# A change to a kernel

A Trainium2 kernel in Tile. Each change is traced through the code before it is run; then its result is given, and at the end why.

## The inputs

The reference program's inputs, by name, type and shape:

~~~text
x: float32 [8, 2048, 128]
adj: int32 [2048, 2048]
L0_gnn_W: float32 [128, 128]
L0_gnn_a: float32 [256, 1]
L0_gnn_node_weights: float32 [2048]
L0_gnn_node_bias: float32 [2048]
L0_gnn_ln_gamma: float32 [128]
L0_gnn_ln_beta: float32 [128]
L1_gnn_W_q: float32 [128, 128]
L1_gnn_W_k: float32 [128, 128]
L1_gnn_W_v: float32 [128, 128]
L1_gnn_W_o: float32 [128, 128]
L1_gnn_b_o: float32 [128]
L2_gnn_W_self: float32 [128, 128]
L2_gnn_b_self: float32 [128]
L2_gnn_W_neigh: float32 [128, 128]
L2_gnn_b_neigh: float32 [128]
L3_gnn_W: float32 [128, 128]
L3_gnn_a: float32 [256, 1]
~~~

## The kernel

This version passes the check below. Parts that the changes do not touch are left out, as marked.

~~~python
import math
from contextlib import ExitStack
import concourse.bass as bass
import concourse.tile as tile
from concourse import mybir
from concourse.masks import make_identity
from concourse._compat import with_exitstack
F32 = mybir.dt.float32
BF16 = mybir.dt.bfloat16
FP8 = mybir.dt.float8e4
I8 = mybir.dt.int8
I32 = mybir.dt.int32
AF = mybir.ActivationFunctionType
ALU = mybir.AluOpType
AX = mybir.AxisListType
P = 128
# ... lines 17 to 19 left out
HIGHEST = 3.0e38
UP = float(2.0**80)
# ... lines 22 to 47 left out
):
    nc = tc.nc
    B, N, F = x.shape
    T = N // P
    G = T // 4
# ... lines 53 to 55 left out
    const = pool("const", 1)
# ... lines 57 to 59 left out
    ep = pool("ep", 4)
    tp = pool("tp", 2)
    op = pool("op", 1)
    mp = pool("mp", 4)
    mg = pool("mg", 2)
    mtp = pool("mtp", 3)
    bp = pool("bp", 1)
    h0p = pool("h0p", 1)
    sp2 = pool("sp2", 1)
    hp3 = pool("hp3", 4)
# ... lines 70 to 80 left out
    count = [0]
    def new(pool_, tag, s, shape, dt=F32):
        count[0] += 1
        return pool_.tile(list(shape), dt, tag=tag, name=f"{s}_{count[0]}")
    def small(s, shape, dt=F32):
        return new(sl if s.startswith("ln_") else sm, s, s, shape, dt)
    unread = []
    held = [0]
    def psum(s, shape=(P, 4, P), dt=F32, n=1):
        while held[0] + len(unread) + n > 3:
            unread.pop(0)[0]()
        ts = [new(ps2, "ps2", s, shape, dt) for _ in range(n)]
        return ts[0] if n == 1 else ts
    def later(f):
        unread.append([f])
        return unread[-1]
    def settle(item=None):
        for u in [u for u in unread if item is None or u is item]:
# ... lines 99 to 111 left out
    def load_x(b):
        ts = []
        for g in range(G):
            t = new(xp, "x", "x", (P, 4, F))
            nc.sync.dma_start(out=t, in_=x_chunk(b, g))
            ts.append(t)
        xs[b].extend(ts)
    ident = const.tile([P, P], F32, name="ident")
    make_identity(nc, ident)
    ident_bf = const.tile([P, P], BF16, name="ident_bf")
    nc.vector.tensor_copy(ident_bf, ident)
    stack = const.tile([P, HD], F32, name="stack")
    nc.vector.tensor_reduce(
        stack, ident.rearrange("p (g d) -> p d g", g=4), AX.X, ALU.add
    )
    neg_half = const.tile([P, T], F32, name="neg_half")
    nc.gpsimd.memset(neg_half, -0.5)
    def load_w(name, ap):
        t = const.tile([P, P], F32, name=name)
        nc.scalar.dma_start(out=t, in_=ap)
        return t
    def load_row(name, ap):
# ... lines 134 to 140 stand in the diff
    wo = load_w("wo", W_o)
# ... lines 142 to 159 stand in the diff
    nc.vector.tensor_copy(cols, pcol)
    nw1 = const.tile([P, T], F32, name="nw1")
    nc.vector.tensor_scalar(nw1, cols[:, 0:T], 1.0, None, ALU.add)
    nb = cols[:, T : 2 * T]
# ... lines 164 to 176 stand in the diff
    mg_all = [
        dr.tile([P, T, n * P], FP8, tag=f"mg{k}", name=f"mg_all{k}")
        for k, (_, n) in enumerate(GROUPS)
    ]
    dv_all = dr.tile([T, P], F32, tag="dv", name="dv_all")
    hb_all = [dr.tile([P, 4, P], F32, tag=f"hb{g}", name=f"hb_all{g}") for g in range(G)]
# ... lines 183 to 192 stand in the diff
                self.add(weight * max(len(fns) / len(stages), 0.5), *fns)
        @property
        def weight(self):
            return sum(w for w, _ in self)
    def run(steps):
        for _, fns in steps:
            settle()
            for f in fns:
                f()
        settle()
    def merged(a, b, share=1.0):
        out = Steps()
        wa, wb = a.weight, b.weight
        done = 0.0
        k = 0
        for w, fns in a:
            out.add(w, *fns)
            done += w
            gone = sum(v for v, _ in b[:k])
            while k < len(b) and gone / wb < done / wa / share:
                out.add(*((b[k][0],) + tuple(b[k][1])))
                gone += b[k][0]
                k += 1
        for w, fns in b[k:]:
            out.add(w, *fns)
        return out
    def norm_stages(src, dst, relu=False):
        st = {}
        def stats(g):
            s = small("ln_s", (P, 4, 6))
            mv = small("ln_mv", (P, 4, 2))
            t = src(g)
            for k in range(4):
                nc.vector.bn_stats(s[:, k, :], t[:, k, :])
            for k in range(4):
                nc.vector.bn_aggr(mv[:, k, :], s[:, k, :])
            ve = small("ln_ve", (P, 4))
            nc.vector.tensor_scalar(ve, mv[:, :, 1], EPS, None, ALU.add)
            st[g] = (mv, ve)
        def root(g):
            mv, ve = st[g]
            r = small("ln_r", (P, 4))
            nc.gpsimd.tensor_tensor(r, ve, neg_half[:, 0:4], ALU.pow)
            st[g] = (mv, r)
        def apply(g):
            mv, r = st.pop(g)
            t, d = src(g), dst(g)
            for k in range(4):
                nc.vector.tensor_scalar(
                    d[:, k, :], t[:, k, :], mv[:, k, 0:1], r[:, k : k + 1],
                    ALU.subtract, ALU.mult,
                )
        def shift(g):
            mv, r = st[g]
            m = small("ln_m", (P, 4))
            nc.vector.scalar_tensor_tensor(m, mv[:, :, 0], -1.0, r, ALU.mult, ALU.mult)
            st[g] = (m, r)
        def apply_relu(g):
            m, r = st.pop(g)
            t, d = src(g), dst(g)
            for k in range(4):
                nc.scalar.activation(
                    d[:, k, :], t[:, k, :], AF.Relu, bias=m[:, k : k + 1], scale=r[:, k : k + 1]
                )
        return [stats, root, shift, apply_relu] if relu else [stats, root, apply]
    def turn(src, dst, func=AF.Copy, to=None):
        pt = psum("ptr")
        for k in range(4):
            nc.tensor.transpose(pt[:, k, :], src[:, k, 0:P], ident)
        def read():
            nc.scalar.activation(dst, flat(pt), func)
            if to is not None:
                nc.sync.dma_start(out=to, in_=dst)
        later(read)
    def rows_times(srcT, w, name):
        pt = psum(name)
        for k in range(4):
            nc.tensor.matmul(pt[:, k, :], srcT[:, k * P : (k + 1) * P], w, start=True, stop=True)
        return pt
    def along_free(col, dst):
        n = col.shape[1]
        pt = psum("prow", (n, P))
        nc.tensor.transpose(pt, col, ident)
        def read():
            row = small("row", (T, P))[0:n, :]
            nc.vector.tensor_copy(row, pt)
            d = new(dr2, "rowd", "rowd", (T, P))
            nc.sync.dma_start(out=d[0:n, :], in_=row)
            nc.sync.dma_start(
                out=dst, in_=d[0:n, :].rearrange("t p -> (t p)").partition_broadcast(P)
            )
        later(read)
    def gat_scores(st, g, hT, a12):
        if g == 0:
            st["s1"] = small("s1", (P, T))
            st["s2"] = small("s2", (P, T))
            st["s2a"] = small("s2a", (P, T))
            st["s2n"] = small("s2n", (P, T))
        c = slice(4 * g, 4 * g + 4)
        pc = psum("psc", (P, 4, 2))
        for k in range(4):
            nc.tensor.matmul(pc[:, k, :], hT[:, k * P : (k + 1) * P], a12, start=True, stop=True)
        def read():
            nc.vector.tensor_copy(st["s1"][:, c], pc[:, :, 0])
            nc.vector.tensor_copy(st["s2"][:, c], pc[:, :, 1])
            nc.vector.tensor_scalar(st["s2a"][:, c], st["s2"][:, c], ALPHA, None, ALU.mult)
            nc.vector.tensor_scalar(st["s2n"][:, c], st["s2"][:, c], -1.0 / UP, None, ALU.mult)
        later(read)
# ... lines 301 to 311 stand in the diff
        )
    def gat_loop(st, finish, maxima):
        steps = Steps()
        gr = {}
        def fetch(k):
            i0, n = GROUPS[k]
            gr[k] = {"mt": [], "e": {}}
        def fetch_mask(k, half):
            i0, n = GROUPS[k]
            t = new(mtp, "mt", "mg", (P, 8, n * P), FP8)
            nc.sync.dma_start(out=t, in_=mg_all[k][:, half * 8 : half * 8 + 8, :])
            gr[k]["mt"].append(t)
        def maximum(k, q):
            i0, n = GROUPS[k]
            if maxima and q < n:
                gat_maximum(st, i0 + q)
        def shifts(k):
            i0, n = GROUPS[k]
            s1 = st["s1"][:, i0 : i0 + n]
            u = small("gu", (P, 3))[:, 0:n]
            nc.vector.tensor_tensor(u, s1, st["mn"][:, i0 : i0 + n], ALU.subtract)
            m = small("gm", (P, 3))[:, 0:n]
            nc.vector.scalar_tensor_tensor(m, u, ALPHA, u, ALU.mult, ALU.max)
            cab = small("cab", (P, 6))[:, 0 : 2 * n]
            nc.vector.tensor_tensor(cab[:, 0:n], s1, m, ALU.subtract)
            nc.vector.scalar_tensor_tensor(
                cab[:, n : 2 * n], s1, ALPHA, m, ALU.mult, ALU.subtract
            )
            gr[k]["cab"] = cab
        def spread(k):
            n = GROUPS[k][1]
            t = new(abp, "ab", "ab", (P, 2 * n * P))
            along_free(gr[k]["cab"], t)
            gr[k]["a"], gr[k]["b"] = t[:, 0 : n * P], t[:, n * P : 2 * n * P]
        def ahead(k):
            if k >= len(GROUPS):
# ... lines 348 to 396 left out
        def ended(k, jp):
            if jp != T // 2 - 1:
                return
            i0, n = GROUPS[k]
# ... lines 401 to 408 left out
        for fns in ahead(0):
            steps.add(2.0, *fns)
        items = []
        for k in range(len(GROUPS)):
            items += [(k, jp) for jp in range(T // 2)] + [None]
        stages = [low, high, exps, masked, product, ended, closed]
        nxt = []
        for step in range(len(items) + len(stages) - 1):
            fns = []
            if step < len(items) and items[step]:
                k, jp = items[step]
                if jp == 0:
                    nxt = ahead(k + 1)
                if 0 < jp <= len(nxt):
                    fns += nxt[jp - 1]
            for s in reversed(range(len(stages))):
                if 0 <= step - s < len(items) and items[step - s]:
                    fns.append(lambda f=stages[s], a=items[step - s]: f(*a))
            steps.add(2.6, *fns)
        return steps
    def layer0_ahead(b):
        st, h, hT, h2T = {}, {}, {}, {}
        def load(g):
            h[g] = new(hp3, "h", "h", (P, 4, P))
            nc.sync.dma_start(out=h[g], in_=x_chunk(b, g))
        def weigh(g):
            for k in range(4):
                t = 4 * g + k
                nc.gpsimd.tensor_scalar(
                    h[g][:, k, :], h[g][:, k, :], nw1[:, t : t + 1], nb[:, t : t + 1],
                    ALU.mult, ALU.add,
                )
        def turned(g):
            hT[g] = chunk("h0T")
            turn(h.pop(g), hT[g])
        def project(g):
            if g == 0:
                st["haug"] = new(h0p, "h0", "haug", (P, T, P + 1))
                nc.gpsimd.memset(st["haug"][:, :, P : P + 1], 1.0)
            pt = rows_times(hT.pop(g), w0, "ph")
            later(lambda: nc.scalar.copy(st["haug"][:, 4 * g : 4 * g + 4, 0:P], pt))
        def hv(g):
            return st["haug"][:, 4 * g : 4 * g + 4, 0:P]
        def scale(g):
            nc.gpsimd.tensor_tensor(hv(g), hv(g), bc_mid(gam, 4), ALU.mult)
        def shift(g):
            nc.gpsimd.tensor_tensor(hv(g), hv(g), bc_mid(bet, 4), ALU.add)
        def turned2(g):
            h2T[g] = chunk("h0nT")
# ... lines 458 to 464 stand in the diff
            + norm_stages(hv, hv)
            + [scale, shift, turned2, lambda g: gat_scores(st, g, h2T.pop(g), a12_0)],
            1.0,
        )
        return st, steps
    def layer0_maxima(st):
        steps = Steps()
        st["mn"] = None
        for it in range(T):
            steps.add(1.0, lambda it=it: gat_maximum(st, it))
        return steps
    def layer0_loop(b, st, maxima=False):
        xb = xs[b]
        def finish(i0, n, acc, rec):
            hq = new(hpp, "hp", "hp", (P, 3, P))
            ex = new(hpp, "ex", "ex", (P, 3, P))
            for q in range(n):
                nc.vector.scalar_tensor_tensor(
                    hq[:, q, :], acc[:, q, 0:P], rec[:, q : q + 1], st["haug"][:, i0 + q, 0:P],
                    ALU.mult, ALU.add,
                )
            nc.scalar.activation(ex[:, 0:n, :], hq[:, 0:n, :], AF.Exp)
            def add():
                for q in range(n):
                    xg = xb[(i0 + q) // 4][:, (i0 + q) % 4, :]
                    nc.vector.scalar_tensor_tensor(xg, ex[:, q, :], 1.0, xg, ALU.min, ALU.add)
# ... lines 491 to 497 stand in the diff
        qd = [new(dr2, f"qd{g}", "qd", (P, 512)) for g in range(G)]
        kd = [new(dr2, f"kd{g}", "kd", (P, 512)) for g in range(G)]
        vd = [new(dr2, f"vd{g}", "vd", (NH, P, 4, HD)) for g in range(G)]
        attn[b] = (qd, kd, vd)
        ready[b] = 0
        def hdst(g):
            if g not in h:
                h[g] = new(hp3, "h", "h", (P, 4, P))
            return h[g]
        def turned(g):
            hT[g] = chunk("h1T")
            turn(h.pop(g), hT[g], AF.Relu)
            nc.gpsimd.tensor_tensor(xb[g], xb[g], bc_mid(bo1, 4), ALU.add)
        def project(g):
            pq = psum("pq", (P, 512))
            nc.tensor.matmul(pq, wq, hT[g], start=True, stop=True)
            def read_q():
                qs = chunk("qs")
                nc.scalar.activation(qs, pq, AF.Copy, scale=-1.0 / (math.sqrt(HD) * UP))
                nc.sync.dma_start(out=qd[g], in_=qs)
            later(read_q)
            pk = psum("pk", (P, 512))
            nc.tensor.matmul(pk, wk, hT[g], start=True, stop=True)
            def read_k():
                kc = chunk("kc")
                nc.scalar.copy(kc, pk)
                nc.sync.dma_start(out=kd[g], in_=kc)
            later(read_k)
        def project_v(g):
            pv = rows_times(hT.pop(g), wv, "pv")
            def read_v():
                vc = chunk("vc")
                nc.scalar.copy(
                    vc.rearrange("p (h k d) -> p h k d", h=NH, k=4),
                    pv.rearrange("p k (h d) -> p h k d", h=NH),
                )
                nc.sync.dma_start(
                    out=vd[g].rearrange("h p k d -> p h (k d)"),
                    in_=vc.rearrange("p (h c) -> p h c", h=NH),
# ... lines 537 to 549 stand in the diff
        hd = [new(dr2, f"hd{g}", "hd", (P, 512)) for g in range(G)]
        def hdst(g):
            if g not in h:
                h[g] = new(hp3, "h", "h", (P, 4, P))
            return h[g]
        def part0(g):
            if g == 0:
                st["hm"] = new(bp, "big", "hm", (P, T, 3, P), BF16)
# ... lines 558 to 560 left out
        def rest0(g):
            nc.vector.scalar_tensor_tensor(
                h[g], h[g], 0.0, st["hm"][:, 4 * g : 4 * g + 4, 0, :], ALU.max, ALU.subtract
            )
        def part1(g):
            nc.scalar.copy(st["hm"][:, 4 * g : 4 * g + 4, 1, :], h[g])
        def rest1(g):
            nc.vector.tensor_tensor(
                st["hm"][:, 4 * g : 4 * g + 4, 2, :], h[g],
# ... lines 570 to 581 stand in the diff
            st["mt", g, half] = t
        def gather(g, q):
            if q == 0:
                st["pa"] = new(psg, "g", "pagg", (P, 512))
            for j in range(2 * q, 2 * q + 2):
                for s in range(3):
# ... lines 588 to 595 left out
        def mean(g):
            dv = chunk("dv")
            nc.sync.dma_start(
                out=dv,
                in_=dv_all[4 * g : 4 * g + 4, :].rearrange("t p -> (t p)").partition_broadcast(P),
            )
            st["hT"] = chunk("h2T")
            nc.sync.dma_start(out=st["hT"], in_=hd[g])
            st["ag"] = chunk("agT")
            nc.vector.tensor_tensor(st["ag"], st["pa"], dv, ALU.mult)
        def combine(g):
            pt = psum("pn")
            for k in range(4):
                c = slice(k * P, (k + 1) * P)
                nc.tensor.matmul(pt[:, k, :], st["hT"][:, c], wself, start=True, stop=False)
                nc.tensor.matmul(pt[:, k, :], st["ag"][:, c], wneigh, start=False, stop=True)
            hb = chunk("hb")
            nc.sync.dma_start(out=hb, in_=flat(hb_all[g]))
            def read():
                y = chunk("y")
                nc.vector.tensor_tensor(y, flat(pt), hb, ALU.add)
                xg = flat(xb[g])
                nc.vector.scalar_tensor_tensor(xg, y, 0.0, xg, ALU.max, ALU.add)
            later(read)
        agg = Steps()
        agg.add(0.3, lambda: fetch(0, 0))
        for g in range(G):
            for q in range(8):
                fns = []
                if q == 1:
                    fns.append(lambda g=g: fetch(g, 1))
                if q == 4 and g + 1 < G:
                    fns.append(lambda g=g: fetch(g + 1, 0))
                if q == 2 and g:
                    fns.append(lambda g=g: combine(g - 1))
                fns.append(lambda g=g, q=q: gather(g, q))
# ... lines 632 to 639 stand in the diff
            if g not in h:
                h[g] = new(hp3, "h", "h", (P, 4, P))
            return h[g]
        def turned(g):
            hT[g] = chunk("h3T")
# ... lines 645 to 662 stand in the diff
                xg = xb[it // 4][:, it % 4, :]
                nc.vector.scalar_tensor_tensor(
                    xg, acc[:, q, 0:P], rec[:, q : q + 1], xg, ALU.mult, ALU.add
                )
                if it % 4 == 3:
                    g = it // 4
                    nc.sync.dma_start(
                        out=out[b, g * 512 : (g + 1) * 512, :].rearrange("(t p) f -> p t f", p=P),
# ... lines 671 to 677 stand in the diff
        assert ready[b] == G
        qd, kd, vd = attn[b]
        r = slice(hh * HD, (hh + 1) * HD)
        k = new(kp, "ks", "ks", (P, 512))
        v = new(kp, "vv", "vv", (P, T, HD))
        for g in range(G):
# ... lines 684 to 686 left out
    def queries(b, ib, hh):
        t = new(qp, "qr", "qr", (P, 256))
        src = attn[b][0][ib // 2][hh * HD : (hh + 1) * HD, (ib % 2) * 256 : (ib % 2) * 256 + 256]
# ... lines 690 to 692 left out
    def mask_rows(b, it):
        t = new(mp, "pm", "pm", (P, N), I8)
        nc.sync.dma_start(out=t, in_=pm_all[it])
        masks[b, it] = t
    def scores(blk, t):
        b, hh = blk["b"], blk["hh"]
        blk["sc"] = psum("sc", (P, 1024), n=2)
        held[0] += 2
        for g in range(4):
            r = slice(g * HD, (g + 1) * HD)
# ... lines 703 to 709 left out
    def masked_scores(blk, t):
        b = blk["b"]
        e = new(ep, "e", "e", (P, N))
        pm = masks[b, 2 * blk["ib"] + t]
        mh = small("amh", (P, 2))
# ... lines 715 to 720 left out
        nc.vector.tensor_tensor(blk["mn"][:, t : t + 1], mh[:, 0:1], mh[:, 1:2], ALU.min)
        blk["e"].append(e)
    def exponentials(blk, t):
        nc.scalar.activation(
            blk["e"][t], blk["e"][t], AF.Exp, scale=-1.0, bias=blk["mn"][:, t : t + 1],
            accum_out=blk["ao"]["sum"][:, t, blk["hh"] : blk["hh"] + 1],
        )
    def turned(blk, w):
        pt = psum("pt", (P, 4, 2, P))
# ... lines 730 to 735 left out
    def copied(blk, w):
        eT = new(tp, "eT", "eT", (P, 4, 256))
# ... lines 738 to 754 left out
    def finished(blk):
        pair, ib, b, ao = blk["pair"], blk["ib"], blk["b"], blk["ao"]
        p = blk["hh"] // 2
        def copy():
            ao[p] = new(op, f"oT{p}", "oT", (P, 512))
            nc.scalar.copy(ao[p], flat(pair["acc"]))
            if p == 1:
                ao["rec"] = new(op, "rec", "rec", (P, 2, P))
                inv = small("ainv", (P, 2, NH))
                nc.vector.reciprocal(inv, ao["sum"])
                nc.vector.tensor_copy(
                    ao["rec"].rearrange("p t (h d) -> p t h d", h=NH),
                    inv.unsqueeze(3).to_broadcast([P, 2, NH, HD]),
                )
        def gather():
            ao["ps"] = psum("po", (P, 2, 256))
            for h in range(NH):
                nc.tensor.matmul(
                    ao["ps"][h * HD : (h + 1) * HD, 0, :],
                    stack,
                    ao[h // 2][:, (h % 2) * 256 : (h % 2) * 256 + 256],
# ... lines 776 to 778 left out
            for t in range(2):
                nc.tensor.transpose(
                    ao["ps"][:, 1, t * P : (t + 1) * P],
                    ao["rec"][:, t, :],
                    ident,
                )
            ao["weigh"] = later(weighed)
        def inverses():
            if "rT" not in ao:
                ao["rT"] = new(op, "rT", "rT", (P, 256))
                nc.scalar.copy(ao["rT"], ao["ps"][:, 1, :])
        def weighed():
            inverses()
            ao["T"] = new(op, "aoT", "aoT", (P, 256))
            nc.vector.tensor_tensor(ao["T"], ao["ps"][:, 0, :], ao["rT"], ALU.mult)
        def back():
            pw = psum("pwo", (P, 2, P))
            for t in range(2):
                nc.tensor.matmul(
                    pw[:, t, :], ao["T"][:, t * P : (t + 1) * P], wo, start=True, stop=True
# ... lines 799 to 805 stand in the diff
            return [wait, copy]
        return [
            wait, copy, wait, gather, inverses, lambda: settle(ao["weigh"]), wait, back, wait,
            lambda: settle(ao["last"]),
        ]
    blocks = [(b, ib, hh) for b in range(B) for ib in range(N // 256) for hh in range(NH)]
    SUB = 12
    state = {"exp": None, "old": None, "older": None, "ahead": None, "pair": None, "ao": None}
    def block_steps(n):
        blk = {"e": [], "eT": {}}
        def begin():
            if n < len(blocks):
                b, ib, hh = blocks[n]
                blk.update(b=b, ib=ib, hh=hh)
                if n == 0:
                    for t in range(2):
                        mask_rows(0, t)
                    heads(0, 0)
                    state["ahead"] = queries(b, ib, hh)
                blk["q"] = state["ahead"]
                blk["mn"] = small("amn", (P, 2))
                if hh % 2 == 0:
                    state["pair"] = {}
                blk["pair"] = state["pair"]
                if hh == 0:
                    state["ao"] = {"sum": small("asum", (P, 2, NH))}
                blk["ao"] = state["ao"]
            else:
                blk["none"] = True
            state["new"] = blk
        def prefetch():
            if n + 1 < len(blocks):
                b, ib, hh = blocks[n + 1]
                if (b, hh) not in ks_t:
                    heads(b, hh)
                state["ahead"] = queries(b, ib, hh)
                if hh in (2, 3) and (ib < N // 256 - 1 or b + 1 < B):
                    b2, i2 = (b, ib + 1) if ib < N // 256 - 1 else (b + 1, 0)
                    mask_rows(b2, 2 * i2 + hh - 2)
        def real(k):
            return state[k] is not None and "none" not in state[k]
        def sub(t, s):
            def go():
                if t == 0 and s == 0:
                    begin()
# ... lines 851 to 864 left out
                if s in (3, 4) and real("old"):
                    turned(old, 2 * t + s - 3)
                if s in (4, 5) and real("old"):
                    copied(old, 2 * t + s - 4)
                if s == 2 and t == 0:
                    prefetch()
                    if real("older") and older["hh"] % 2 == 1:
                        pending.extend(finished(older))
                if pending:
                    pending.pop(0)()
                if t == 1 and s == 5:
                    state["older"], state["old"] = old, blk
# ... lines 877 to 938 stand in the diff
                lo, hi = max(i0, 4 * g), min(i0 + n, 4 * g + 4)
                if lo < hi:
                    nc.sync.dma_start(
                        out=mt_all[g][:, :, (lo - 4 * g) * P : (hi - 4 * g) * P],
                        in_=mg_all[k][:, :, (lo - i0) * P : (hi - i0) * P],
                    )
    ENGINES = {
        mybir.EngineType.PE,
        mybir.EngineType.DVE,
        mybir.EngineType.Activation,
        mybir.EngineType.Pool,
# ... lines 950 to 964 stand in the diff
        per = SUB * NH * (N // 256)
        LAG = 2 * SUB + 14
        pos = [0]
        def work(side, end):
            first = pos[0]
            side = [
                (w / len(fns), f, k == 0) for w, fns in side for k, f in enumerate(fns)
            ]
            total, done, k = sum(w for w, _, _ in side), 0.0, 0
            def one(w, f, first):
                if first:
                    settle()
                f()
                return w
            while pos[0] < end:
                mains[pos[0]]()
                pos[0] += 1
                want = total * (pos[0] - first) / (end - first)
                while k < len(side) and done <= want:
                    done += one(*side[k])
                    k += 1
            for item in side[k:]:
                one(*item)
            settle()
        sts = {}
        for b in range(B):
# ... lines 991 to 997 stand in the diff
                sts[1], pre = layer0_ahead(1)
                side.extend(pre)
                side.add(0.0, regroup)
            if b + 1 < B:
                xs[b + 1] = []
                side.insert(0 if b else len(side), (0.0, [lambda b=b: gat_rows(sts[b + 1])]))
                top = layer0_maxima(sts[b + 1])
                side.extend(merged(agg, top) if agg else top)
# ... lines 1006 to 1012 stand in the diff
                if loop3:
                    side.extend(merged(loop3, tail, 0.7))
                else:
# ... lines 1016 to 1035 stand in the diff
    "L0_gnn_W",
    "L0_gnn_a",
    "L0_gnn_node_weights",
    "L0_gnn_node_bias",
    "L0_gnn_ln_gamma",
    "L0_gnn_ln_beta",
    "L1_gnn_W_q",
# ... lines 1043 to 1054 left out
def kernel(**inputs):
# ... lines 1056 to 1062 left out
    for name in _INS:
        a = _np.ascontiguousarray(inputs[name])
        arrays[f"in_{name}_dram"] = a
        args.append(
            nc.dram_tensor(
# ... lines 1068 to 1070 left out
    for i, (shape, dtype) in enumerate(_OUTS):
        dt = _mybir.dt.from_np(_np.dtype(dtype))
        args.append(nc.dram_tensor(f"out_{i}_dram", shape, dt, kind="ExternalOutput").ap())
# ... lines 1074 to 1078 left out
~~~

## The check

Each version is built for the chip and then run in the instruction-level simulator with its race detector on. The run must end, and the outputs must be finite and agree with the reference within bounds. A version can fail by a data race, a semaphore race, a deadlock, NaN or inf, wrong values, a read of memory that it has not written, or a refusal by the build. The simulator fills memory that was never written with NaN and refuses most reads of bytes that still belong to an earlier tile. Tile gives a tile its slot at its first write; tiles of one tag take their slots in the order in which the code first writes them, while other ready work may be reordered; a deadlock over slots is found when the kernel is built.

## Change 1, to the kernel above

~~~diff
--- before.py
+++ after.py
@@ -134,7 +134,15 @@
         t = const.tile([P, P], F32, name=name)
         nc.scalar.dma_start(out=t, in_=ap.partition_broadcast(P))
         return t
+    NR = 2 * T + 4
+    rows = const.tile([NR, P], F32, name="rows")
+    nc.scalar.dma_start(out=rows[0:T], in_=node_w.rearrange("(t p) -> t p", p=P))
+    nc.scalar.dma_start(out=rows[T : 2 * T], in_=node_b.rearrange("(t p) -> t p", p=P))
+    nc.scalar.dma_start(out=rows[2 * T : 2 * T + 2], in_=a0.rearrange("(c f) o -> c (f o)", c=2))
+    nc.scalar.dma_start(out=rows[2 * T + 2 : NR], in_=a3.rearrange("(c f) o -> c (f o)", c=2))
     w0 = load_w("w0", W0)
+    gam = load_row("gam", ln_g)
+    bet = load_row("bet", ln_b)
     wq = load_w("wq", W_q)
     wk = load_w("wk", W_k)
     wv = load_w("wv", W_v)
@@ -142,18 +150,9 @@
     wself = load_w("wself", W_self)
     wneigh = load_w("wneigh", W_neigh)
     w3 = load_w("w3", W3)
-    gam = load_row("gam", ln_g)
-    bet = load_row("bet", ln_b)
     bo1 = load_row("bo1", b_o)
     bself = load_row("bself", b_self)
     bneigh = load_row("bneigh", b_neigh)
-    nc.vector.tensor_scalar(bo1, bo1, -1.0, None, ALU.add)
-    NR = 2 * T + 4
-    rows = const.tile([NR, P], F32, name="rows")
-    nc.scalar.dma_start(out=rows[0:T], in_=node_w.rearrange("(t p) -> t p", p=P))
-    nc.scalar.dma_start(out=rows[T : 2 * T], in_=node_b.rearrange("(t p) -> t p", p=P))
-    nc.scalar.dma_start(out=rows[2 * T : 2 * T + 2], in_=a0.rearrange("(c f) o -> c (f o)", c=2))
-    nc.scalar.dma_start(out=rows[2 * T + 2 : NR], in_=a3.rearrange("(c f) o -> c (f o)", c=2))
     cols = const.tile([P, NR], F32, name="cols")
     pcol = psum("pcol", (P, NR))
     nc.tensor.transpose(pcol, rows, ident[:NR, :NR])
@@ -164,13 +163,15 @@
     a12_0 = cols[:, 2 * T : 2 * T + 2]
     a12_3 = cols[:, 2 * T + 2 : NR]
     w3T = const.tile([P, P], F32, name="w3T")
-    pw3 = psum("pw3", (P, P))
-    nc.tensor.transpose(pw3, w3, ident)
-    nc.vector.tensor_copy(w3T, pw3)
     wa3 = const.tile([P, 2], F32, name="wa3")
-    pwa = psum("pwa", (P, 2))
-    nc.tensor.matmul(pwa, w3, a12_3, start=True, stop=True)
-    nc.vector.tensor_copy(wa3, pwa)
+    def late_constants():
+        nc.vector.tensor_scalar(bo1, bo1, -1.0, None, ALU.add)
+        pw3 = psum("pw3", (P, P))
+        nc.tensor.transpose(pw3, w3, ident)
+        nc.vector.tensor_copy(w3T, pw3)
+        pwa = psum("pwa", (P, 2))
+        nc.tensor.matmul(pwa, w3, a12_3, start=True, stop=True)
+        nc.vector.tensor_copy(wa3, pwa)
     GROUPS = [(0, 3), (3, 3), (6, 3), (9, 3), (12, 2), (14, 2)]
     pm_all = [dr.tile([P, N], I8, tag=f"pm{it}", name=f"pm_all{it}") for it in range(T)]
     mt_all = [dr.tile([P, T, 512], FP8, tag=f"mt{g}", name=f"mt_all{g}") for g in range(G)]
@@ -183,10 +184,11 @@
     class Steps(list):
         def add(self, weight, *fns):
             self.append((weight, fns))
-        def skewed(self, n, stages, weight):
+        def skewed(self, items, stages, weight):
+            n = len(items)
             for step in range(n + len(stages) - 1):
                 fns = [
-                    (lambda f=stages[s], i=step - s: f(i))
+                    (lambda f=stages[s], i=items[step - s]: f(i))
                     for s in reversed(range(len(stages)))
                     if 0 <= step - s < n
                 ]
@@ -301,11 +303,12 @@
     def gat_rows(st):
         st["s2b"] = new(sp2, "s2b", "s2b", (P, N))
         along_free(st["s2n"], st["s2b"])
-    def gat_maximum(st, it):
+    def gat_maximum(st, it, pm=None):
         if st.get("mn") is None:
             st["mn"] = small("mn", (P, T))
-        pm = new(mg, "pm", "pmg", (P, N), I8)
-        nc.sync.dma_start(out=pm, in_=pm_all[it])
+        if pm is None:
+            pm = new(mg, "pm", "pmg", (P, N), I8)
+            nc.sync.dma_start(out=pm, in_=pm_all[it])
         dump = new(op, "dump", "dump", (P, N), BF16)
         nc.vector.tensor_tensor_reduce(
             dump, st["s2b"], pm, UP, HIGHEST, ALU.add, ALU.min, st["mn"][:, it : it + 1]
@@ -458,7 +461,7 @@
             turn(hv(g), h2T[g])
         steps = Steps()
         steps.skewed(
-            G,
+            range(G),
             [load]
             + norm_stages(lambda g: h[g], lambda g: h[g], relu=True)
             + [weigh, turned, project]
@@ -491,7 +494,7 @@
                     nc.vector.scalar_tensor_tensor(xg, hq[:, q, :], 0.0, xg, ALU.max, ALU.add)
             return [add]
         return gat_loop(st, finish, maxima)
-    attn, ready = {}, {}
+    attn, ready, summed = {}, {}, []
     def before_attention(b):
         xb = xs[b]
         h, hT = {}, {}
@@ -537,13 +540,13 @@
                 )
                 ready[b] += 1
             later(read_v)
-        steps = Steps()
-        steps.skewed(
-            G,
-            norm_stages(lambda g: xb[g], hdst) + [turned, project, project_v],
-            1.0,
-        )
-        return steps
+        def some(gs):
+            steps = Steps()
+            steps.skewed(
+                gs, norm_stages(lambda g: xb[g], hdst) + [turned, project, project_v], 1.0
+            )
+            return steps
+        return some
     def layer2(b):
         xb = xs[b]
         st, h = {}, {}
@@ -570,12 +573,16 @@
                 st["hm"][:, 4 * g : 4 * g + 4, 1, :], ALU.subtract,
             )
             del h[g]
-        steps = Steps()
-        steps.skewed(
-            G,
-            norm_stages(lambda g: xb[g], hdst) + [part0, rest0, part1, rest1],
-            4.0,
-        )
+        def some(gs):
+            def begin(g):
+                assert summed.count((b, g)) == 2
+            steps = Steps()
+            steps.skewed(
+                gs,
+                [begin] + norm_stages(lambda g: xb[g], hdst) + [part0, rest0, part1, rest1],
+                4.0,
+            )
+            return steps
         def fetch(g, half):
             t = new(mtp, "mt", "mt", (P, 8, 512), FP8)
             nc.sync.dma_start(out=t, in_=mt_all[g][:, half * 8 : half * 8 + 8, :])
@@ -632,8 +639,8 @@
                 agg.add(0.3, *fns)
             agg.add(0.3, lambda g=g: mean(g))
         agg.add(1.0, lambda: combine(G - 1))
-        return steps, agg
-    def layer3(b):
+        return some, agg
+    def layer3(b, last=False):
         xb = xs[b]
         st, h, hT = {}, {}, {}
         def hdst(g):
@@ -645,18 +652,45 @@
             turn(h.pop(g), hT[g], AF.Relu)
         def project(g):
             if g == 0:
-                st["haug"] = new(bp, "big", "haug", (P, T, P + 1))
+                st["haug"] = new(*((h0p, "h0") if last else (bp, "big")), "haug", (P, T, P + 1))
                 nc.gpsimd.memset(st["haug"][:, :, P : P + 1], 1.0)
             pt = rows_times(hT[g], w3T, "ph3")
             later(lambda: nc.scalar.copy(st["haug"][:, 4 * g : 4 * g + 4, 0:P], pt))
+        def score(g):
+            gat_scores(st, g, hT.pop(g), wa3)
+        def fetch(g):
+            st["pm", g] = new(ep, "e", "pmq", (P, T, 512), I8)
+            for it in range(T):
+                nc.sync.dma_start(
+                    out=st["pm", g][:, it, :], in_=pm_all[it][:, g * 512 : (g + 1) * 512]
+                )
+        def rows(g):
+            if g == 0:
+                st["s2b"] = new(sp2, "s2b", "s2b", (P, N))
+                st["mnq"] = small("mnq", (P, T, G))
+            c = slice(g * 512, (g + 1) * 512)
+            along_free(st["s2n"][:, 4 * g : 4 * g + 4], st["s2b"][:, c])
+        def maxima(g, q):
+            for it in range(4 * q, 4 * q + 4):
+                dump = new(op, "dump", "dump", (P, 512), BF16)
+                nc.vector.tensor_tensor_reduce(
+                    dump, st["s2b"][:, g * 512 : (g + 1) * 512], st["pm", g][:, it, :],
+                    UP, HIGHEST, ALU.add, ALU.min, st["mnq"][:, it, g : g + 1],
+                )
+        def least(g):
+            if g == G - 1:
+                st["mn"] = small("mn", (P, T))
+                nc.vector.tensor_reduce(st["mn"], st["mnq"], AX.X, ALU.min)
+        stages = norm_stages(lambda g: xb[g], hdst) + [turned, project, score]
         pre = Steps()
-        pre.skewed(
-            G,
-            norm_stages(lambda g: xb[g], hdst)
-            + [turned, project, lambda g: gat_scores(st, g, hT.pop(g), wa3)],
-            1.0,
-        )
-        pre.add(1.0, lambda: gat_rows(st))
+        if last:
+            stages = [fetch] + stages + [rows] + [
+                lambda g, q=q: maxima(g, q) for q in range(4)
+            ] + [least]
+            pre = [[(1.0, [lambda f=f, g=g: f(g)]) for f in stages] for g in range(G)]
+        else:
+            pre.skewed(range(G), stages, 1.0)
+            pre.add(1.0, lambda: gat_rows(st))
         def finish(i0, n, acc, rec):
             for q in range(n):
                 it = i0 + q
@@ -671,7 +705,7 @@
                         in_=xb[g],
                     )
             return []
-        return pre, gat_loop(st, finish, True)
+        return pre, gat_loop(st, finish, not last)
     pending = []
     ks_t, vv_t, masks = {}, {}, {}
     def heads(b, hh):
@@ -799,7 +833,10 @@
                 )
             k = 2 * (ib % 2)
             xg = xs[b][ib // 2][:, k : k + 2, :]
-            ao["last"] = later(lambda: nc.vector.tensor_tensor(xg, pw, xg, ALU.add))
+            def add():
+                nc.vector.tensor_tensor(xg, pw, xg, ALU.add)
+                summed.append((b, ib // 2))
+            ao["last"] = later(add)
         def wait():
             pass
         if p == 0:
@@ -877,62 +914,56 @@
             return go
         return [sub(t, s) for t in range(2) for s in range(6)]
     nsum = const.tile([P, T], F32, name="nsum")
-    def mask_steps():
-        steps = Steps()
-        st = {}
-        def one(it):
-            at = new(ep, "e", "adj", (P, N), I32)
-            nc.sync.dma_start(out=at, in_=adj[it * P : (it + 1) * P, :])
-            nb01 = new(op, "dump", "nb01", (P, N), BF16)
-            nc.vector.tensor_scalar(nb01, at, 0.0, None, ALU.is_gt)
-            pmt = new(mp, "pm", "pmt", (P, N), I8)
-            nc.scalar.activation(
-                pmt, nb01, AF.Copy, scale=-64.0, bias=64.0, accum_out=nsum[:, it : it + 1]
-            )
-            nc.sync.dma_start(out=pm_all[it], in_=pmt)
-            gk = next(k for k, (i, n) in enumerate(GROUPS) if i <= it < i + n)
-            i0, n = GROUPS[gk]
-            if it == i0:
-                st["m"] = new(ep, "e", "mst", (P, T, n * P), FP8)
-            c = (it - i0) * P
-            for g in range(T // 8):
-                pt = psum("pmask", (P, 8, P), BF16)
-                for k in range(8):
-                    jt = g * 8 + k
-                    nc.tensor.transpose(pt[:, k, :], nb01[:, jt * P : (jt + 1) * P], ident_bf)
-                dst = st["m"][:, g * 8 : (g + 1) * 8, c : c + P]
-                if g == 0:
-                    nc.vector.tensor_copy(dst, pt, saturate=False)
-                else:
-                    nc.scalar.copy(dst, pt, saturate=False)
-            if it == i0 + n - 1:
-                nc.sync.dma_start(out=mg_all[gk], in_=st["m"])
-        for it in range(T):
-            steps.add(5.0, lambda it=it: one(it))
-        def degrees():
-            cnt = const.tile([P, T], F32, name="cnt")
-            nc.vector.tensor_scalar(cnt, nsum, -1.0 / 64.0, float(N), ALU.mult, ALU.add)
-            has = const.tile([P, T], F32, name="has")
-            nc.vector.tensor_scalar(has, cnt, 0.0, None, ALU.is_gt)
-            deg = const.tile([P, T], F32, name="deg")
-            nc.vector.tensor_scalar(deg, cnt, 1.0, None, ALU.max)
-            dinv = const.tile([P, T], F32, name="dinv")
-            nc.vector.reciprocal(dinv, deg)
-            pt = psum("pdv", (T, P))
-            nc.tensor.transpose(pt, dinv, ident)
-            row = small("row", (T, P))
-            nc.vector.tensor_copy(row, pt)
-            nc.sync.dma_start(out=dv_all, in_=row)
-            for g in range(G):
-                hb = new(hp3, "h", "hbs", (P, 4, P))
-                for k in range(4):
-                    nc.vector.scalar_tensor_tensor(
-                        hb[:, k, :], bneigh, has[:, 4 * g + k : 4 * g + k + 1], bself,
-                        ALU.mult, ALU.add,
-                    )
-                nc.sync.dma_start(out=hb_all[g], in_=hb)
-        steps.add(5.0, degrees)
-        return steps
+    nb01, pmt, mst = {}, {}, {}
+    def mask_turned(it):
+        at = new(ep, "e", "adj", (P, N), I32)
+        nc.sync.dma_start(out=at, in_=adj[it * P : (it + 1) * P, :])
+        nb01[it] = new(tp, "eT", "nb01", (P, N), BF16)
+        nc.vector.tensor_scalar(nb01[it], at, 0.0, None, ALU.is_gt)
+        gk = next(k for k, (i, n) in enumerate(GROUPS) if i <= it < i + n)
+        i0, n = GROUPS[gk]
+        if it == i0:
+            mst[gk] = new(ep, "e", "mst", (P, T, n * P), FP8)
+        c = (it - i0) * P
+        for g in range(T // 8):
+            pt = psum("pmask", (P, 8, P), BF16)
+            for k in range(8):
+                jt = g * 8 + k
+                nc.tensor.transpose(pt[:, k, :], nb01[it][:, jt * P : (jt + 1) * P], ident_bf)
+            def read(g=g, pt=pt):
+                nc.scalar.copy(mst[gk][:, g * 8 : (g + 1) * 8, c : c + P], pt, saturate=False)
+                if g == 1 and it == i0 + n - 1:
+                    nc.sync.dma_start(out=mg_all[gk], in_=mst[gk])
+            later(read)
+    def mask_raised(it):
+        pmt[it] = new(mp, "pm", "pmt", (P, N), I8)
+        nc.scalar.activation(
+            pmt[it], nb01.pop(it), AF.Copy, scale=-64.0, bias=64.0,
+            accum_out=nsum[:, it : it + 1],
+        )
+        nc.sync.dma_start(out=pm_all[it], in_=pmt[it])
+    def degrees():
+        cnt = const.tile([P, T], F32, name="cnt")
+        nc.vector.tensor_scalar(cnt, nsum, -1.0 / 64.0, float(N), ALU.mult, ALU.add)
+        has = const.tile([P, T], F32, name="has")
+        nc.vector.tensor_scalar(has, cnt, 0.0, None, ALU.is_gt)
+        deg = const.tile([P, T], F32, name="deg")
+        nc.vector.tensor_scalar(deg, cnt, 1.0, None, ALU.max)
+        dinv = const.tile([P, T], F32, name="dinv")
+        nc.vector.reciprocal(dinv, deg)
+        pt = psum("pdv", (T, P))
+        nc.tensor.transpose(pt, dinv, ident)
+        row = small("row", (T, P))
+        nc.vector.tensor_copy(row, pt)
+        nc.sync.dma_start(out=dv_all, in_=row)
+        for g in range(G):
+            hb = new(hp3, "h", "hbs", (P, 4, P))
+            for k in range(4):
+                nc.vector.scalar_tensor_tensor(
+                    hb[:, k, :], bneigh, has[:, 4 * g + k : 4 * g + k + 1], bself,
+                    ALU.mult, ALU.add,
+                )
+            nc.sync.dma_start(out=hb_all[g], in_=hb)
     def regroup():
         for k, (i0, n) in enumerate(GROUPS):
             for g in range(G):
@@ -950,15 +981,53 @@
     }
     with tc.manual_schedule(engines=ENGINES):
         st0, pre = layer0_ahead(0)
+        first = Steps()
+        def mask(it):
+            first.add(0.0, lambda: mask_turned(it))
+            first.add(0.0, lambda: mask_raised(it))
+        for k, step in enumerate(pre):
+            first.append(step)
+            if k in (4, 8, 12, 16):
+                mask((k - 4) // 4)
+        first.add(0.0, lambda: gat_rows(st0))
         xs[0] = []
+        first.add(0.0, lambda: mask_turned(4))
+        first.add(0.0, late_constants)
+        for it in range(6):
+            first.add(0.0, lambda it=it: gat_maximum(st0, it, pmt.pop(it)))
+            if it == 0:
+                first.add(0.0, lambda: mask_raised(4))
+            if it == 1:
+                mask(5)
+        run(first)
         load_x(0)
-        masks_all = mask_steps()
-        early, late = Steps(masks_all[:10]), Steps(masks_all[10:])
-        rest = merged(early, pre)
-        rest.add(1.0, lambda: gat_rows(st0))
-        rest.extend(merged(layer0_loop(0, st0, True), late, 0.35))
-        rest.extend(before_attention(0))
-        run(rest)
+        loop = layer0_loop(0, st0)
+        quarters = [before_attention(0)]
+        beside = {}
+        def put(at, *fns):
+            for k, f in enumerate(fns):
+                beside.setdefault(at + k, []).append(f)
+        start = len(loop) - 9 * len(GROUPS) - 6
+        for it in range(6, T):
+            k, q = ((it - 6) // 3, (it - 6) % 3) if it < 12 else (2 + (it - 12) // 2, it % 2)
+            put(
+                start + 9 * k + 3 * q,
+                lambda it=it: mask_turned(it),
+                lambda it=it: mask_raised(it),
+                lambda it=it: gat_maximum(st0, it, pmt.pop(it)),
+            )
+        put(start + 9 * 4, degrees)
+        queue = []
+        for k, step in enumerate(loop):
+            run([step])
+            if k in beside:
+                run([(0.0, beside[k])])
+            for g, group in enumerate((1, 2, 3, 5)):
+                if k == start + 9 * group + 13:
+                    queue.extend(quarters[0]([g]))
+            if queue:
+                run([queue.pop(0)])
+        run(queue)
         mains = []
         for n in range(len(blocks) + 2):
             mains.extend(block_steps(n))
@@ -991,7 +1060,7 @@
             side = Steps()
             if b >= 1:
                 pre2, agg = layer2(b - 1)
-                side.extend(pre2)
+                side.extend(pre2(range(G)))
                 pre3, loop3 = layer3(b - 1)
             else:
                 agg = pre3 = loop3 = None
@@ -1006,7 +1075,7 @@
                 side.add(0.0, lambda b=b: load_x(b + 1))
                 loop0 = layer0_loop(b + 1, sts[b + 1])
                 side.extend(merged(loop0, pre3, 0.85) if pre3 else loop0)
-                tail = before_attention(b + 1)
+                tail = before_attention(b + 1)(range(G))
                 if 0 < b < B - 2:
                     sts[b + 2], pre0 = layer0_ahead(b + 2)
                     tail.extend(pre0)
@@ -1016,20 +1085,26 @@
                     side.extend(tail)
             else:
                 side.extend(agg + pre3 + loop3)
+                pre2, agg = layer2(B - 1)
+                side.extend(pre2(range(G - 1)))
             if b == 0:
                 work(side, per - SUB - 2)
                 sts[2], side = layer0_ahead(2)
             work(side, (b + 1) * per + LAG if b + 1 < B else len(mains))
         assert not pending
-        pre2, agg = layer2(B - 1)
-        pre3, loop3 = layer3(B - 1)
-        rest = Steps(pre2)
-        ahead = list(pre3)
+        pre3, loop3 = layer3(B - 1, True)
+        ahead, queue = list(pre2([G - 1])), []
+        rest = Steps()
         for k, step in enumerate(agg):
+            if ahead:
+                rest.append(ahead.pop(0))
             rest.append(step)
-            if k > 13 and k % 9 == 5:
-                rest.append(ahead.pop(0))
-        run(rest + ahead + loop3)
+            if queue:
+                rest.append(queue.pop(0))
+            if k > 9 and k % 9 == 3:
+                queue.extend(pre3[k // 9 - 1])
+        assert not ahead
+        run(rest + queue + pre3[G - 1] + loop3)
 _INS = [
     "x",
     "adj",
~~~

### Trace

1. The hunks, in order.
- Constants: `rows`, `gam` and `bet` load earlier. The `bo1` decrement, `w3T` and `wa3` move into `late_constants()`.
- `skewed` takes a list of items. `gat_maximum` may take a ready `pm`.
- `before_attention` and `layer2` return `some(gs)`. `summed` is a build-time list that `begin` asserts on.
- `layer3(last)`: `haug` in `h0`, `pmq` in `ep` tag `e`, `mnq`, and per-quarter `s2b` and minima.
- Masks: `mask_turned`, `mask_raised` and `degrees`; `nb01` moves from `dump` to `tp` tag `eT`.
- Prologue: `first`, `beside`, `queue`. End: part of `pre2` moves into the last `work`, and the tail is interleaved anew.

2. Are the moved constants written before they are read? `cols` still follows `rows`, and `w0`, `gam` and `bet` precede `layer0_ahead`. `late_constants` runs inside `first`. `bo1` is first read in `turned` of `before_attention`, and `w3T` and `wa3` in layer 3, all later. Its two PSUM tiles are copied at once by VectorE. Closed.

3. Are there enough steps in `pre` for the masks? The stages are load 1, relu norm 4, weigh/turned/project 3, norm 3, and four more: 15. With 4 items that gives 18 steps, 0..17. `k in (4, 8, 12, 16)` therefore emits masks 0..3.

4. Can the `mp` tag `pm`, 4 slots, jam? `pmt` 0..3 fill it. Then `gat_maximum(0)` reads `pmt[0]`, and only afterwards `mask_raised(4)` writes the fifth tile; `gat_maximum(1)` precedes `mask(5)`. Every reader of the oldest tile, its store included, is issued before the slot is wanted. In the loop each tile is consumed two steps after `mask_turned`. No cycle follows.

5. `nb01`: 2048 bf16 is 4096 bytes, and `eT` `(P, 4, 256)` fp32 is 4096 too. Two slots serve; `nb01[it]` is read by the transposes and then by `mask_raised(it)`, before the next `mask_turned`. `mst` is 16·384 = 6144 bytes in an 8192-byte `e` slot. Its first write is in the deferred `read`. Does it come after the next `adj`? `run` calls `settle()` before and after each step, so it does not. At most one `mst` and one `adj` are live, in four slots. The store of `mg_all[gk]` comes with `g == 1`, queued after the `g = 0` read.

6. Do minima and masks arrive before the loop wants them? Items are 6·9 = 54 and stages 7, so the loop ends with 60 steps and `start = len(loop) - 54 - 6` is item step 0. `first` makes tiles 0..5, groups 0 and 1. Tile 6 goes to start+0..2, tile 8 to start+6..8; `ahead(2)` begins at start+10. Tiles 9..11 end at start+17, before start+19. Tiles 12 and 13 end at start+23, before `ahead(4)` at start+28. Tiles 14 and 15 end at start+32, before start+37. `degrees` at start+36 follows `mask_raised(15)` at start+31, so all of `nsum` is written.

7. Does a quarter of `before_attention(0)` read x too early? The last item of group k is at 9k+7, `ended` at 9k+12, `closed` at 9k+13. The queue is extended after the step at 9·group+13. Quarter 0 needs tiles 0..3, so group 1; quarter 1 needs 4..7, group 2; quarter 2 needs 8..11, group 3; quarter 3 needs 12..15, group 5, at start+58 of 59. The bodies of `ended` and `closed` are left out, so where `add` is called is not printed; the +13 fits the `closed` stage. `run(queue)` finishes before `mains`, so `ready[0] == G`.

8. Can the assertion in `begin` fail? For b−1, quarter 3 ends with block 31: `finished` enters `pending` at 33·12+2 = 398 and its ten items end at 407, which is 23 into the next batch. The side starts at LAG = 38. That holds.

9. For the last batch, `pre2(range(G - 1))` stands at the end of the side. Quarter 2 ends with block 23: 25·12+2+9 = 311. The work spans 38 to 408, 370 steps. Weights: pre2 22, agg 12.1, pre3 6, loop3 at least 156, new pre2 10 steps at 2.0, which is 20. `begin(2)` falls after at least 200 of about 216, over 90 percent, around 380. 380 exceeds 311, and `begin(0)` and `begin(1)` have earlier needs. `hm` in the single `big` slot follows the last reader of layer 3's `haug`, since `loop3` precedes it in the side.

10. Does the tail gather read `hm` before quarter 3 is written? `pre2([3])` has 8 steps: begin, stats, root, apply, part0, rest0, part1, rest1. One goes before each of agg 0..7. `gather(0, 6)` is agg 7 and reads j = 12 and 13; `rest1(3)` is placed just before it. All three parts are issued before that read, and Tile adds the cross-engine wait. `st` and `h` are the same closure as in the earlier call.

11. Does `pre3[g]` read x before `combine(g)`? `combine(0)` is agg 1+9+2 = 12; `k % 9 == 3` fires at 12, 21, 30 with indices 0, 1, 2, and the first pop comes a step later, after `settle()`. `combine(3)` is agg 37, before `pre3[3]`. The quarters run in order, so `s1`, `haug`, `s2b` and `mnq` are created at g = 0.

12. The last layer's buffers. `haug` in `h0` has the shape of the layer-0 tile, whose readers have ended; this avoids the `big` slot that `hm` holds during agg. `pmq` is 16·512 = 8192 bytes, four tiles for four `e` slots, after attention. `rows(g)` transposes 4 columns into `(4, P)`, and 4·128 = 512 fills the slice. `maxima` q = 0..3 writes all 16 `it` of column g, so `mnq` is full at `least(3)`. A min over four quarter minima equals the whole one; an empty quarter gives about 64·2^80, below HIGHEST.

13. Chunk tiles in the tail: `h3T` (agg 17 to 19) can overlap `dv`, `h2T` and `agT` (agg 18), four live. The buffer count is left out, so no finding rests on it. `mnq` is 256 bytes per slot, small growth.

14. New operands: the `tensor_tensor_reduce` has SBUF inputs starting at partition 0, so the cross-quadrant hang of the Trainium skill's VectorE page does not arise. ScalarE now reads both mask tiles from PSUM into SBUF, legal for that engine. Closed.

15. Weighing: no step reached a fault. The riskiest new access is `gather(0, 6)` reading `hm` of the last quarter; it is closed by `rest.append(ahead.pop(0))` standing before `rest.append(step)`, with 8 steps against agg 7. The remaining doubt lies in the left-out `closed` and pool sizes. The forecast is a pass.

Verdict before the run: it passes the check (chance of passing: 80 in 100).

### Result

The version passed the check. It also gave the right result on a Trainium2 chip.

## Why change 1 passed

A near version deadlocked:

~~~text
DeadlockException: Deadlock detected!
Tile haug_9868_47070 (needed by I-47071, InstMemset from kernel.py::656) is waiting for a slot of tag 'big' of pool 'bp' (bufs=1); all of that tag's slots are held by hm_9815_46752.
Tile mg_10014_47608 (needed by I-47609, InstDMACopy from kernel.py::325) is waiting for a slot of tag 'mt' of pool 'mtp' (bufs=3); all of that tag's slots are held by mg_10004_47583, mt_9893_47157, mt_9911_47243.
If the tiles on a line above must be live at the same time, raise bufs= for their tag or give some of them another tag.
  line 1149, in kernel: with _tile.TileContext(nc) as tc:
~~~

From that version to this one:

~~~diff
--- before.py
+++ after.py
@@ -653,5 +653,5 @@
         def project(g):
             if g == 0:
-                st["haug"] = new(bp, "big", "haug", (P, T, P + 1))
+                st["haug"] = new(*((h0p, "h0") if last else (bp, "big")), "haug", (P, T, P + 1))
                 nc.gpsimd.memset(st["haug"][:, :, P : P + 1], 1.0)
             pt = rows_times(hT[g], w3T, "ph3")
@@ -1097,7 +1097,7 @@
         rest = Steps()
         for k, step in enumerate(agg):
-            rest.append(step)
             if ahead:
                 rest.append(ahead.pop(0))
+            rest.append(step)
             if queue:
                 rest.append(queue.pop(0))
~~~

The easiest place to break is layer 3's `haug` in the tail. `bp` gives `big` one slot, and `hm` holds it until the last `gather`, agg 35. The change starts `pre3[0]` after agg 12. Its stages pop one per agg step from 13, so `project(0)` and the memset of `haug` come after agg 18, with the gathers of groups 2 and 3 still to come.

What keeps it right is `st["haug"] = new(*((h0p, "h0") if last else (bp, "big")), ...)`. The layer-0 tile of `h0` has no readers left by then.

The near version asked `big` for it. The message says so: haug_9868_47070, needed by InstMemset, waits for a slot held by hm_9815_46752. The `mt` line shows the knock-on: mt_9893 and mt_9911, named after haug_9868, are still held. The cycle is likely this: later stages of `pre3` wait behind the stuck memset of `haug`, and the gathers that would free `hm` stand behind them on TensorE. The message does not name that part.

The kernel before the change was safe because `k % 9 == 5` popped only three steps, at 14, 23 and 32, while `project(0)` is step 4 of `pre3`, so it ran after agg. That a new tile waits while another holds its tag's only slot comes from the message. The chip run confirms the passing version; the build refused the near one.

The trace in hindsight. The forecast was right. Step 12 decided it, in one clause: `haug` in `h0` "avoids the big slot that hm holds during agg". It did not follow the wait that the old slot would cause. Step 15 ranked `gather(0, 6)` as riskiest instead; the order in step 10 does close that, and the second hunk shows that the near version issued `gather(0, 6)` before `rest1(3)`, but the message is about the slot alone.

Recounted: 18 steps in `pre`, 60 in the loop after those of `ahead(0)`, 398 to 407 for the last sum, weights 22, 12.1, 6, at least 156 and 20, and `combine(0)` at agg 12.

Step 7 rests on the left-out bodies of `ended` and `closed`, step 8 on the left-out `old` lines, step 13 on an unprinted buffer count. The pass settles those doubts for this schedule.

To carry over. When a change moves a stage ahead of work that still reads a single-slot tile, find the stage's first write into each tag with one buffer and check that the holder's last reader is issued before it. Here the new `haug` needed another tag because later gathers still read `hm`.
